# A change to a kernel

A Trainium2 kernel in raw Bass. Each change is traced through the code before it is run; then its result is given, and at the end why.

## The inputs

From the reference program:

~~~python
kernel_name = 'mk_recurrent_d2_jaxref_r4_41cfc6'
~~~

The reference program's inputs, by name, type and shape:

~~~text
L0_attn_x: float32 [4, 1024, 256]
L0_attn_qkv_w: float32 [256, 768]
L0_attn_qkv_b: float32 [768]
L0_attn_proj_w: float32 [256, 256]
L0_attn_proj_b: float32 [256]
L0_attn_rel_bias: float32 [127, 16]
L0_ffn_w_router: float32 [256, 32]
L0_ffn_w_gate: float32 [32, 256, 256]
L0_ffn_w_up: float32 [32, 256, 256]
L0_ffn_w_down: float32 [32, 256, 256]
L1_attn_Wq: float32 [256, 256]
L1_attn_bq: float32 [256]
L1_attn_Wk: float32 [256, 256]
L1_attn_bk: float32 [256]
L1_attn_Wv: float32 [256, 256]
L1_attn_bv: float32 [256]
L1_ffn_Wg: float32 [256, 8]
L1_ffn_bg: float32 [8]
L1_ffn_W1: float32 [8, 256, 1024]
L1_ffn_b1: float32 [8, 1024]
L1_ffn_W2: float32 [8, 1024, 256]
L1_ffn_b2: float32 [8, 256]
~~~

## The kernel

This version passes the check below. Parts that the changes do not touch are left out, as marked.

~~~python
import numpy as np
import concourse.bass as bass
from concourse import mybir
F32 = mybir.dt.float32
I32 = mybir.dt.int32
ALU = mybir.AluOpType
ACT = mybir.ActivationFunctionType
AX = mybir.AxisListType
P = 128
BATCH, SEQ, D = 4, 1024, 256
T = BATCH * SEQ
NT = T // P
# ... lines 13 to 15 left out
HD = D // HEADS
PAIRS = HEADS // 2
E0, F0 = 32, 256
CAP = -(-5 * T // (4 * E0))
SLOTS0 = E0 * CAP
E1, F1, TOPK = 8, 1024, 2
PAIR_SLOTS, SINGLE_SLOTS = T * TOPK // (2 * P), E1
SLOT_TILES = [2] * PAIR_SLOTS + [1] * SINGLE_SLOTS
SLOT_AT = [sum(SLOT_TILES[:n]) for n in range(len(SLOT_TILES))]
NSLOT = len(SLOT_TILES)
TILES1 = sum(SLOT_TILES)
# ... lines 27 to 29 left out
UNIT_EPS, TOPK_EPS = 1e-8, 1e-8
CONST_COLS = {}
def constants():
    p = np.arange(P)
    parts = [
        ("ident", np.eye(P)),
        ("before", (p[:, None] < p[None, :])),
        ("upto", (p[:, None] <= p[None, :])),
        ("ones", np.ones((P, P))),
        ("head_scale", np.stack([(p // HD % 2 == e) * HD ** -0.5 for e in range(2)], 1)),
# ... lines 40 to 46 stand in the diff
    at = 0
# ... lines 48 to 50 left out
    const = np.concatenate([a for _, a in parts], 1).astype(np.float32)
# ... lines 52 to 65 left out
    def wait_ge(self, sem, value):
        if self.seen.get(sem, 0) < value:
            self.engine.wait_ge(sem, value)
            self.seen[sem] = value
# ... lines 70 to 72 left out
    def step(self):
        self.n += 1
        return 1
class Use:
    def __init__(self, bank, before, filled, emptied):
        self.bank, self.before, self.filled, self.emptied = bank, before, filled, emptied
class Banks:
    def __init__(self):
        self.fills, self.frees, self.use = [0] * 8, [0] * 8, {}
    def take(self, item, bank, frees=1):
        before = self.frees[bank]
        self.fills[bank] += 1
        self.frees[bank] += frees
        self.use[item] = Use(bank, before, self.fills[bank], self.frees[bank])
GT = 4 * CAP // P
GROUP = 4
UNITS, UW, UT, SR, PR0, STEPS = NT // 2, 4, 2 * P, 2, 3, 2 * NT
FIRST_TILES = 7
RR, TILES0, ROWS_AT_ONCE = 4, SLOTS0 // P, 8
FIRST_EXPERT_STEP = 8
POOL_STEPS = [*range(9), *range(50, STEPS)]
QUARTERS = NT // 4
# ... lines 95 to 99 left out
    def add(what, *at):
        item = (what, *at)
        plan.append(item)
        if what in ("q", "v", "pturn", "oturn", "proj", "rows", "down"):
            banks.take(item, bank_of("misc"))
        elif what == "k":
            banks.take(item, bank_of("misc"), 2)
        elif what == "gu":
            banks.take(item, bank_of("gu"))
        elif what == "score":
            banks.take(item, at[0] % 2)
        elif what == "pv":
            banks.take((*item, 0), 6)
            banks.take((*item, 1), 7)
        elif what == "turn":
            layer, g = at
            for t in range(g, g + 8, 2):
                banks.take(("turn", layer, t // 2), (4, 5)[(t // 2) % 2])
        elif what == "logits0" and at[0] in (8, 24):
            banks.take(("logits0", at[0] // 16), 6 + at[0] // 16)
        elif what == "route0_count":
            for i in range(2):
                banks.take(("before0", i), 4 + i)
                banks.take(("total0", i), 6 + i)
        elif what == "route0_sum":
            banks.take(item, 4)
        elif what == "fold":
            for n in range(3):
                for c in range(KD):
                    banks.take(("wf", n, c), c)
            banks.take(("bf",), 2)
        elif what == "route1":
            banks.take(item, 4)
    def routing():
        for what in ("best", "hot", "count", "put", "rows", "sum", "known", "get", "gate"):
# ... lines 135 to 191 left out
    route, ffn, combine = routing(), experts(), combination()
# ... lines 193 to 206 left out
    for what in "qkv":
# ... lines 208 to 228 left out
    for _ in combine:
        pass
    return plan
CH = 2 * P
CHUNKS, PER_BATCH = T // CH, SEQ // CH
QQ, KK, VV = 0, 1, 2
HR, FIRST_H_BANK = 3, 2
WR = 3
# ... lines 237 to 243 stand in the diff
        item = (what, *at)
        plan.append(item)
        if what == "spectra":
            for n in (KK, VV, QQ):
                turns["spectra"] += 1
                banks.take(("spectra", at[0], n), turns["spectra"] % 2)
        elif what == "nyq_count":
            banks.take(("nyq_upto",), 2)
            banks.take(("nyq_total",), 3)
        elif what == "route1_count":
            banks.take(("before1",), 4)
            banks.take(("total1",), 5)
        elif what == "nyq_turn":
            banks.take(item, 6)
        elif what in ("rows_of", "inverse"):
            banks.take(item, 7)
        elif what == "xg_turn":
            banks.take(item, 6)
        elif what == "w1":
            if at[0] == 0:
                for c in range(HR):
                    banks.take((*item, c), FIRST_H_BANK + c)
        elif what == "w2":
            banks.take(item, 5)
# ... lines 268 to 273 left out
    add("magnitudes", 0)
# ... lines 275 to 280 stand in the diff
    for n in range(2):
        add("load_rows1", n)
    add("nyq_turn")
    add("spectra", 2)
# ... lines 285 to 296 stand in the diff
            add("spectra", ch + 2)
        if ch < CHUNKS:
            add("bind", ch)
        add("w2", n)
        if ch + 1 < CHUNKS:
# ... lines 302 to 312 stand in the diff
    top, SBUF_END = [16512], 229344
    def place(name, shape, dtype=F32):
        size = 4
        for n in shape[1:]:
            size *= n
        t = nc.alloc_sbuf_tensor_at(name, list(shape), dtype, offset=top[0])
        top[0] += -(-size // 32) * 32
        assert top[0] <= SBUF_END, (name, top[0])
        return t
    def dram(name, shape):
        return nc.dram_tensor(name, shape, F32, kind="Internal").ap()
    signal = nc.alloc_semaphore
# ... lines 325 to 328 left out
    use = banks.use
    full = [signal(f"bank{b}_full") for b in range(8)]
# ... lines 331 to 355 stand in the diff
    rstd = place("rstd", [P, NT])
# ... lines 357 to 365 left out
    persistent_top = top[0]
    X = place("X", [P, NT, D])
    xn_base = top[0]
    XN = place("XN", [P, NT, D])
    after_xn = top[0]
    XT = place("XT", [P, NT // 2, KD, 2 * P])
    s_base = top[0]
    S = place("S", [P, NT, D])
# ... lines 374 to 387 left out
    top[0] = s_base + FIRST_TILES * D * 4
# ... lines 389 to 399 left out
    top[0] = l0_work
# ... lines 401 to 415 left out
    top[0] = after_ot
    got0 = place("got0", [P, 2, 4, D])
    top[0] = persistent_top
# ... lines 419 to 430 left out
    top[0] = prob_base
# ... lines 432 to 436 left out
    top[0] = s_base
# ... lines 438 to 440 left out
    hot1 = place("hot1", [P, TOPK, NT, E1])
# ... lines 442 to 445 left out
    best1 = place("best1", [P, TOPK, NT])
    first1 = place("first1", [P, NT])
    sum1 = place("sum1", [P, NT])
# ... lines 449 to 456 left out
    owner = place("owner", [P, 2, NSLOT, E1])
# ... lines 458 to 463 stand in the diff
    hot_tile = place("hot_tile", [P, 2, ROWS_AT_ONCE, TILES1])
# ... lines 465 to 471 stand in the diff
    assert top[0] <= qkv_w_top
    top[0] = qkv_w_top
# ... lines 474 to 486 left out
    s1 = place("s1", [P, 2, 2, D])
    KF = KF1
    top[0] = persistent_top
    WE = place("WE", [P, WR, WEXP])
    assert top[0] <= after_xn
    W1 = [WE[:, i, 0:KD * F1].rearrange("p (k n) -> p k n", k=KD) for i in range(WR)]
    W2 = [WE[:, i, KD * F1:KD * F1 + KF * D].rearrange("p (c n) -> p c n", c=KF) for i in range(WR)]
# ... lines 494 to 514 stand in the diff
    router0_in, qkv_w_in, attn_in = signal("router0_in"), signal("qkv_w_in"), signal("attn_in")
    router1_in, dft_in = signal("router1_in"), signal("dft_in")
    wn_in = [signal(f"wn{n}_in") for n in range(3)]
# ... lines 518 to 520 left out
    route, count_ready, reset_ready = signal("route"), signal("count_ready"), signal("reset_ready")
# ... lines 522 to 539 left out
    x1_saved, xn_saved = signal("x1_saved"), signal("xn_saved")
# ... lines 541 to 545 left out
    wf_in, inv_in, s1_saved = signal("wf_in"), signal("inv_in"), [signal(f"s1_{i}_saved") for i in range(2)]
# ... lines 547 to 550 left out
    weight1_ready, owner_ready = signal("weight1_ready"), signal("owner_ready")
# ... lines 552 to 554 left out
# ... lines 555 to 585 stand in the diff
# ... lines 586 to 588 left out
        def turn(layer, g):
            w.wait_ge(const_in, 16)
            for pair in range(g // 2, g // 2 + 4):
                u = use["turn", layer, pair]
                fill_from(u)
                out_v = PS[:, u.bank, :].rearrange("p (k n) -> p k n", k=KD)
# ... lines 595 to 866 left out
    def vector(e):
        w = Waits(e)
        step, nyq_n, inv_n, bind_n = Count(), Count(), Count(), Count()
# ... lines 870 to 897 left out
        def over_experts(v, n_e):
            return v.unsqueeze(2).to_broadcast([P, NT, n_e])
        def over_tiles(v, n_e):
            return v.unsqueeze(1).to_broadcast([P, NT, n_e])
        def routed():
            w.wait_ge(route, step.n)
# ... lines 904 to 942 left out
        for what, *at in plan0:
# ... lines 944 to 1027 left out
            elif what == "q_bias":
                w.wait_ge(attn_in, 96)
                w.wait_ge(const_in, 16)
                for half in range(2):
                    m = e.tensor_scalar(q_bias[:, half, :], qkv_b[:, 0:KD], C["head_scale"][:, half:half + 1], None,
                                        ALU.mult)
                m.then_inc(q_bias_ready, 1)
            elif what == "k":
                unit, = at
# ... lines 1037 to 1043 stand in the diff
                for c in range(KD):
# ... lines 1045 to 1049 left out
            elif what == "v":
                unit, = at
                i = unit % 2
# ... lines 1053 to 1059 stand in the diff
                split = "p (r e h) -> p r e h"
                for w2 in range(2):
                    rows = slice(64 * w2, 64 * w2 + 64)
                    for half in range(2):
                        src = PS[rows, u.bank, :].rearrange(split, e=2, h=HD)[:, :, half, :]
                        bias = v_bias[rows, :, :].rearrange("p j n -> p (j n)").rearrange(split, e=2, h=HD)[:, :, half, :]
# ... lines 1066 to 1084 left out
            elif what == "pv":
# ... lines 1086 to 1097 left out
                for half in range(2):
                    rows = slice(64 * half, 64 * half + 64)
                    for c in range(KD):
# ... lines 1101 to 1105 left out
                        if half:
                            m.then_inc(free[6 + c], 1)
            elif what == "proj":
# ... lines 1109 to 1114 stand in the diff
                e.tensor_tensor(S[:, t, :], PS[:, u.bank, 0:D], proj_b[:, :], ALU.add).then_inc(free[u.bank], 1)
# ... lines 1116 to 1158 left out
        for what, *at in plan1:
# ... lines 1160 to 1229 left out
            elif what == "route1_slots":
# ... lines 1231 to 1270 left out
                for k in range(TOPK):
                    routed()
                    e.tensor_tensor(tmp1[:, :, :], both1[:, :, :], hot1[:, k, :, :], ALU.mult).then_inc(route, step.step())
                    routed()
# ... lines 1275 to 1280 stand in the diff
                routed()
                e.tensor_copy(tile_f[:, :, :], tile_i[:, :, :]).then_inc(route, step.step())
# ... lines 1283 to 1288 stand in the diff
                        route, step.step())
                e.tensor_scalar(in_singles[:, :], C["slot_start"], singles[:, 0:1], None, ALU.is_ge).then_inc(
                    route, step.step())
                routed()
                e.tensor_reduce(owner_f[:, :, :], owner[:, :, :, :], AX.X, ALU.add).then_inc(route, step.step())
                routed()
                e.tensor_tensor(owner_f[:, 1, :], owner_f[:, 1, :], owner_f[:, 0, :], ALU.subtract).then_inc(
                    route, step.step())
                routed()
                e.tensor_tensor(owner_f[:, 1, :], owner_f[:, 1, :], in_singles[:, :], ALU.mult).then_inc(route, step.step())
# ... lines 1299 to 1309 left out
            elif what == "rows_of":
                w.wait_ge(rows_cut, 1)
                for i, (k, t) in enumerate(ROW_GROUPS):
                    some = slice(t, t + ROWS_AT_ONCE)
                    w.wait_ge(hot_used, i - 1)
                    e.tensor_tensor(hot_tile[:, i % 2, :, :],
                                    C["row_no"][:, 0:TILES1].unsqueeze(1).to_broadcast([P, ROWS_AT_ONCE, TILES1]),
                                    tile_f[:, k, some].unsqueeze(2).to_broadcast([P, ROWS_AT_ONCE, TILES1]),
                                    ALU.is_equal).then_inc(hot_tile_found, 1)
                    e.tensor_tensor(hot_row[:, i % 2, :, :],
                                    C["row_no"].unsqueeze(1).to_broadcast([P, ROWS_AT_ONCE, P]),
                                    in_tile[:, k, some].unsqueeze(2).to_broadcast([P, ROWS_AT_ONCE, P]),
                                    ALU.is_equal).then_inc(hot_row_ready, 1)
                u = use["rows_of",]
                filled_by(u)
# ... lines 1325 to 1351 stand in the diff
                mag = [MAG[:, i3, n, :] for n in range(3)]
                wide = [MAG[:, i3, n, :].unsqueeze(1).to_broadcast([P, 2, CH]) for n in range(3)]
# ... lines 1354 to 1360 left out
                e.reciprocal(mag[KK], mag[KK]).then_inc(inv_step, inv_n.step())
# ... lines 1362 to 1390 left out
                if ch >= 2:
                    u = use["inverse", ch - 2]
                    w.wait_ge(full[u.bank], u.filled)
                e.tensor_tensor(U[:, i, 0, :], PR[:, 1, 0, :], PR[:, 1, 1, :], ALU.add).then_inc(summed, 1)
# ... lines 1395 to 1423 stand in the diff
            w.wait_ge(full[u.bank], u.filled)
        for what, *at in plan0:
# ... lines 1426 to 1445 left out
            elif what == "q":
# ... lines 1447 to 1450 left out
                if unit >= 2:
                    last = use["score", UW * (unit - 1) - 1]
                    w.wait_ge(full[last.bank], last.filled)
                for c in range(KD):
                    src = PS[:, u.bank, c * UT:(c + 1) * UT].rearrange("p (w q) -> p w q", w=UW)
                    for half in range(2):
                        m = e.activation(Q2[:, unit % 2, c, :, half, :], src, ACT.Identity,
                                         bias=q_bias[:, half, c:c + 1], scale=C["head_scale"][:, half:half + 1])
                m.then_inc(free[u.bank], 1)
            elif what == "k":
                unit, = at
# ... lines 1462 to 1468 stand in the diff
                for c in range(KD):
                    src = PS[:, u.bank, c * UT:(c + 1) * UT].rearrange("p (w q) -> p w q", w=UW)
                    for g in range(2):
                        rows = slice(32 * g, 32 * g + 32)
                        m = e.activation(KB[rows, c, :, g, :], src[rows], ACT.Identity,
                                         bias=qkv_b[rows, KD + c:KD + c + 1], scale=1.0)
# ... lines 1475 to 1562 left out
        for what, *at in plan1:
# ... lines 1564 to 1607 left out
            elif what == "w1":
# ... lines 1609 to 1613 left out
                else:
                    last = use["w2", n - 2]
                    w.wait_ge(full[last.bank], last.filled)
                for c in range(KF):
# ... lines 1618 to 1634 stand in the diff
# ... lines 1635 to 1637 left out
            if n >= RR:
                u = use["rows", n - RR]
                w.wait_ge(full[u.bank], u.filled)
            e.indirect_dma_start(
# ... lines 1642 to 1650 stand in the diff
            if what == "route0_rows":
# ... lines 1652 to 1658 stand in the diff
# ... lines 1659 to 1680 left out
            elif what == "mix_gather":
# ... lines 1682 to 1687 left out
                for j in range(4):
                    t = 4 * q + j
                    e.indirect_dma_start(
                        out=got0[:, q % 2, j, :], out_offset=None, in_=result0,
                        in_offset=bass.IndirectOffsetOnAxis(ap=slot_get[:, t:t + 1], axis=0), bounds_check=SLOTS0 - 1,
                        oob_is_err=False).then_inc(got_in[q % 2], 16)
        for what, *at in plan1:
            if what == "spectra":
                ch, = at
                w.wait_ge(squared, ch + 1)
                if ch < 3:
                    w.wait_ge(x1_ready, QUARTERS)
                else:
                    w.wait_ge(q_scaled, ch - 2)
# ... lines 1702 to 1711 stand in the diff
            elif what == "load_rows1":
                n, = at
# ... lines 1714 to 1722 stand in the diff
                        out=xg[:, n % XR, j, :], out_offset=None, in_=xn_dram,
                        in_offset=bass.IndirectOffsetOnAxis(ap=token_of[:, tile:tile + 1], axis=0), bounds_check=T - 1,
# ... lines 1725 to 1739 stand in the diff
            if ex >= 2:
                u = use["gu", ex - 2, 1]
                w.wait_ge(full[u.bank], u.filled)
            for n, name in enumerate(("w_gate", "w_up")):
                e.dma_start(wgt0[:, ex % 2, n, :, :], a[name][ex].rearrange("(k p) n -> p k n", p=P)).then_inc(gu_in[ex % 2], 16)
        def load_down(ex):
            if ex >= 2:
                u = use["down", ex - 2]
                w.wait_ge(full[u.bank], u.filled)
# ... lines 1749 to 1767 left out
        for what, *at in plan0:
# ... lines 1769 to 1781 left out
            elif what == "x_again":
                for i in range(2):
                    w.wait_ge(y0_out[i], 16 * E0)
                for q in range(QUARTERS):
                    e.dma_start(X[:, 4 * q:4 * q + 4, :], x_view[:, 4 * q:4 * q + 4, :]).then_inc(x_in[q], 16)
            elif what == "norm" and at[0] == 0:
                g = at[1]
                w.wait_ge(ln_xn, g + 8)
                e.dma_start(xn0_view[:, g:g + 8, :], XN[:, g:g + 8, :]).then_inc(xn0_saved, 16)
# ... lines 1791 to 1805 stand in the diff
                w.wait_ge(full[u.bank], u.filled)
# ... lines 1807 to 1817 left out
            elif what == "inverse":
# ... lines 1819 to 1826 stand in the diff
                if n < WR:
                    wait_x_free(w)
                else:
                    last = use["w2", n - WR]
                    w.wait_ge(free[last.bank], last.emptied)
                expert = e.value_load(slot_expert[0:1, n:n + 1], min_val=0, max_val=E1 - 1)
                e.dma_start(WE[:, n % WR, :], a["experts1"][bass.ds(expert, 1), :, :].rearrange("o p n -> (o p) n")).then_inc(
                    we_in[n % WR], 16)
            elif what == "load_xs":
# ... lines 1836 to 1852 stand in the diff
# ... lines 1853 to 1889 left out
~~~

## The check

Each version is built for the chip and then run in the instruction-level simulator with its race detector on. The run must end, and the outputs must be finite and agree with the reference within bounds. A version can fail by a data race, a semaphore race, a deadlock, NaN or inf, wrong values, a read of memory that it has not written, or a refusal by the build. The simulator fills memory that was never written with NaN and refuses most reads of bytes that still belong to an earlier tile. The race detector takes semaphore waits and drains, with what follows from them, as order. Queue order serves between TensorE's matmuls and transposes, except in the row-tile case below; on another engine it does not order a compute instruction's write after an earlier compute instruction's read, whatever the distance. It also counts as data races, when nothing orders them, two engines on one PSUM bank and 32-partition quadrant, reads included; two matmuls from different row tiles of one tiling mode into one bank and quadrant; and two Pool instructions in which different Q7 cores both read or both write the same 16 partitions, the cores being counted from each operand's start partition. A wait on an engine's compute instruction covers its earlier compute instructions. Most reads of SBUF or PSUM bytes last written under another tensor's name are refused, padding included.

## Change 1, to the kernel above

~~~diff
--- before.py
+++ after.py
@@ -40,7 +40,7 @@
         ("iota0", np.tile(np.arange(E0), (P, 1))),
         ("iota0_low", np.tile(np.arange(E0) - E0, (P, 1))),
         ("iota1_low", np.tile(np.arange(E1) - E1, (P, 1))),
-        ("result_row", (np.arange(TOPK * NT) * P)[None, :] + p[:, None] + 1),
+        ("token", (np.arange(NT) * P)[None, :] + p[:, None] + 1),
         ("row_no", np.tile(np.arange(P), (P, 1))),
         ("slot_start", np.tile(np.array(SLOT_AT) * P, (P, 1))),
     ]
@@ -237,7 +237,13 @@
 XR = 3
 YR = 6
 ROW_GROUPS = [(k, t) for t in range(0, NT, ROWS_AT_ONCE) for k in range(TOPK)]
+DX = D + E1
 XS_AT = CHUNKS + 3
+IN_ORDER = XS_AT + 2
+FINAL_AT = IN_ORDER + 3
+PASS_AT_ONCE = 4
+FR, SR1 = 2, 3
+NO_ROW = 2 * T
 def schedule1(banks):
     plan, turns = [], {"spectra": 0}
     def add(what, *at):
@@ -275,6 +281,7 @@
     add("nyq_running")
     add("route1_count")
     add("route1_slots")
+    add("route1_weights")
     for n in range(WR):
         add("load_weights", n)
     add("rows_of")
@@ -285,12 +292,23 @@
     add("bind", 0)
     add("magnitudes", 1)
     add("route1_rest")
+    add("load_sums", 0)
     add("xg_turn", 0)
+    unfinished = list(range(IN_ORDER, NSLOT))
     for n in range(NSLOT):
         ch = n + 1
         if n + 2 < NSLOT:
             add("load_rows1", n + 2)
+        passing = range(QUARTERS)[PASS_AT_ONCE * (n - IN_ORDER):][:PASS_AT_ONCE] if n >= IN_ORDER else ()
+        for q in passing:
+            add("load_pass", q)
         add("w1", n)
+        for q in passing:
+            add("pass", q)
+        if n >= FINAL_AT:
+            for _ in range(2):
+                if unfinished and unfinished[0] < n:
+                    add("final", unfinished.pop(0))
         if n + 1 < NSLOT:
             add("xg_turn", n + 1)
         if ch + 2 < CHUNKS:
@@ -302,11 +320,17 @@
             add("magnitudes", ch + 1)
         if ch - 1 < CHUNKS:
             add("inverse", ch - 1)
+        for q in passing:
+            add("store_pass", q)
         add("y1_out", n)
+        if n + 1 < NSLOT:
+            add("load_sums", n + 1)
         if n + WR < NSLOT:
             add("load_weights", n + WR)
         if n == XS_AT:
             add("load_xs")
+    for n in unfinished:
+        add("final", n)
     add("last")
     return plan
 def build(nc, a, out):
@@ -331,25 +355,24 @@
     free = [signal(f"bank{b}_free") for b in range(8)]
     xn0_dram, result0 = dram("xn0_dram", (T, D)), dram("result0", (SLOTS0, D))
     xn0_view = xn0_dram.rearrange("(t p) d -> p t d", p=P)
-    xn_dram, result1 = dram("xn_dram", (T, D)), dram("result1", (TOPK * T, D))
+    xn_dram, sums = dram("xn_dram", (T, DX)), dram("sums", (T, D))
     wf_dram = dram("wf_dram", (P, 3 * KD * (D + 1)))
-    x1_dram, s1_dram = dram("x1_dram", (T, D)), dram("s1_dram", (T, D))
+    xs_dram = dram("xs_dram", (T, 2 * D))
     x_view = a["x"].rearrange("(t p) d -> p t d", p=P)
-    x1_view = x1_dram.rearrange("(t p) d -> p t d", p=P)
+    xs_view = xs_dram.rearrange("(t p) (h d) -> p h t d", p=P, h=2)
+    x1_view = xs_view[:, 0, :, :]
     xn_view = xn_dram.rearrange("(t p) d -> p t d", p=P)
-    s1_view = s1_dram.rearrange("(t p) d -> p t d", p=P)
     out_view = out.rearrange("(t p) d -> p t d", p=P)
-    result_view = result1.rearrange("(k t p) d -> p k t d", k=TOPK, p=P)
+    sums_view = sums.rearrange("(t p) d -> p t d", p=P)
     const = place("const", [P, CONSTS[0].shape[1]])
     C = {n: const[:, lo:hi] for n, (lo, hi) in CONST_COLS.items()}
     ident = C["ident"]
     gate_eff = place("gate_eff", [P, NT])
     token0_of = place("token0_of", [P, TILES0], I32)
     slot_get = place("slot_get", [P, NT], I32)
-    slot1 = place("slot1", [P, TOPK, NT], I32)
-    weight1 = place("weight1", [P, TOPK, NT])
     token_of = place("token_of", [P, TILES1], I32)
-    result_of = place("result_of", [P, TILES1], I32)
+    sum_to = place("sum_to", [P, TILES1], I32)
+    out_to = place("out_to", [P, TILES1], I32)
     slot_expert = place("slot_expert", [1, NSLOT], I32)
     stats = place("stats", [P, NT, 6])
     mean_var = place("mean_var", [P, NT, 2])
@@ -458,6 +481,10 @@
     owner_f = place("owner_f", [P, 2, NSLOT])
     in_singles = place("in_singles", [P, NSLOT])
     slot_f = place("slot_f", [P, TOPK, NT])
+    slot1 = place("slot1", [P, TOPK, NT], I32)
+    weight1 = place("weight1", [P, TOPK, NT])
+    number1 = place("number1", [P, TOPK, NT])
+    weight_of = place("weight_of", [P, 2, NT, E1])
     tile_i = place("tile_i", [P, TOPK, NT], I32)
     tile_f = place("tile_f", [P, TOPK, NT])
     in_tile = place("in_tile", [P, TOPK, NT])
@@ -465,7 +492,9 @@
     hot_row = place("hot_row", [P, 2, ROWS_AT_ONCE, P])
     row_v = place("row_v", [P, TILES1])
     row_empty = place("row_empty", [P, TILES1])
+    row_later = place("row_later", [P, TILES1])
     row_token = place("row_token", [P, TILES1])
+    row_to = place("row_to", [P, 2, TILES1])
     assert top[0] <= work
     top[0] = work
     Wf = place("Wf", [P, 3, KD, NB])
@@ -494,21 +523,26 @@
     b1 = [WE[:, i, KD * F1 + KF * D:KD * F1 + KF * D + KF] for i in range(WR)]
     b2 = [WE[:, i, WEXP - D:WEXP] for i in range(WR)]
     top[0] = persistent_top + -(-4 * WR * WEXP // 32) * 32
-    xg = place("xg", [P, XR, 2, D])
+    xg = place("xg", [P, XR, 2, DX])
     xgT = place("xgT", [P, 2, KD, 2 * P])
+    chosen = place("chosen", [P, NSLOT, E1])
+    part_w = place("part_w", [P, 2, 2, E1])
+    slot_w = place("slot_w", [P, 2, 2])
     assert top[0] <= after_xn
     top[0] = s_base
     hT = place("hT", [P, 2, KF, 2 * P])
     y1 = place("y1", [P, YR, 2, D])
+    so_far = place("so_far", [P, 2, 2, D])
     assert top[0] <= work
     top[0] = after_xn
     xs = [place(f"xs{q}", [P, 2, 4, D]) for q in range(QUARTERS // 2)]
     assert top[0] <= s_base
     top[0] = work
     xs += [place(f"xs{q}", [P, 2, 4, D]) for q in range(QUARTERS // 2, QUARTERS)]
-    top[0] = persistent_top
-    both = [place(f"both{q}", [P, TOPK, 4, D]) for q in range(QUARTERS)]
-    assert top[0] <= after_xn
+    sums_of = place("sums_of", [P, PASS_AT_ONCE, 4, D])
+    gate_of = place("gate_of", [P, 4, D])
+    xs_of = place("xs_of", [P, SR1, 2, 2 * D])
+    fin = place("fin", [P, FR, 2, D])
     const_in = signal("const_in")
     x_in = [signal(f"x{q}_in") for q in range(QUARTERS)]
     filled = signal("pool_filled")
@@ -555,31 +589,35 @@
     h_full, gelu_done = signal("h_full"), signal("gelu_done")
     rows_cut, hot_tile_found, hot_tile_ready = signal("rows_cut"), signal("hot_tile_found"), signal("hot_tile_ready")
     hot_row_ready, hot_used = signal("hot_row_ready"), signal("hot_used")
-    row_step, rows_ready = signal("row_step"), signal("rows_ready")
+    row_step, rows_ready, number_step = signal("row_step"), signal("rows_ready"), signal("number_step")
     we_in = [signal(f"weights{i}_in") for i in range(WR)]
     xg_in = [signal(f"xg{i}_in") for i in range(XR)]
-    y1_out = [signal(f"y1_{i}_out") for i in range(YR)]
-    both_in = [signal(f"both{q}_in") for q in range(QUARTERS)]
-    weighed, mixed1, gated1, scaled1, out_ready = (signal("weighed"), signal("mixed1"), signal("gated1"),
-                                                   signal("scaled1"), signal("out_ready"))
-    stored = signal("stored")
+    y1_out = signal("y1_out")
+    sums_zeroed, weights_saved = signal("sums_zeroed"), signal("weights_saved")
+    weight_step, chosen_ready, slot_w_step, y_biased, y_summed = (signal("weight_step"), signal("chosen_ready"),
+                                                                  signal("slot_w_step"), signal("y_biased"), signal("y_summed"))
+    so_far_in = [signal(f"so_far{i}_in") for i in range(2)]
+    gated_pass, gate_step, pass_ready, pass_stored = (signal("gated_pass"), signal("gate_step"), signal("pass_ready"),
+                                                      signal("pass_stored"))
+    xs_of_in = [signal(f"xs_of{i}_in") for i in range(SR1)]
+    gated_fin, fin_step, fin_ready = signal("gated_fin"), signal("fin_step"), signal("fin_ready")
+    stored = [signal(f"stored{i}") for i in range(FR)]
     def wait_x_free(w):
         w.wait_ge(x1_saved, 16 * QUARTERS)
         w.wait_ge(xn_saved, 16 * (NT // 8))
         last = use["turn", 1, NT // 2 - 1]
         w.wait_ge(full[last.bank], last.filled)
     def wait_rows_known(w):
-        w.wait_ge(rows_ready, 2)
-        w.wait_ge(weight1_ready, TOPK)
+        w.wait_ge(rows_ready, 3)
+        w.wait_ge(weights_saved, 16)
+        w.wait_ge(chosen_ready, 1)
     def wait_attn1_end(w):
         for i in range(2):
             w.wait_ge(s1_saved[i], 16 * (CHUNKS // 2))
         w.wait_ge(ran, 2 * CHUNKS)
         w.wait_ge(summed, 2 * CHUNKS)
-    def wait_experts_read(w):
-        for n in (NSLOT - 2, NSLOT - 1):
-            u = use["w2", n]
-            w.wait_ge(full[u.bank], u.filled)
+    def wait_sums(w, n):
+        w.wait_ge(y1_out, 16 * sum(SLOT_TILES[:n + 1]))
     def tensor(e):
         w = Waits(e)
         def fill_from(u):
@@ -1037,7 +1075,7 @@
                 u = use["k", unit]
                 filled_by(u)
                 w.wait_ge(attn_in, 96)
-                w.wait_ge(filled, 2)
+                w.wait_ge(filled, 3)
                 if unit:
                     last = use["score", UW * unit - 1]
                     w.wait_ge(full[last.bank], last.filled)
@@ -1053,7 +1091,7 @@
                 u = use["v", unit]
                 filled_by(u)
                 w.wait_ge(attn_in, 96)
-                w.wait_ge(filled, 5)
+                w.wait_ge(filled, 6)
                 if unit >= 2:
                     last = use["pv", 2 * (unit - 2) + 1, 1]
                     w.wait_ge(full[last.bank], last.filled)
@@ -1109,6 +1147,7 @@
                 t, = at
                 u = use["proj", t]
                 filled_by(u)
+                w.wait_ge(sums_zeroed, 16)
                 if t >= FIRST_TILES:
                     w.wait_ge(gate_ready, 1)
                     w.wait_ge(rows0_known, 1)
@@ -1275,6 +1314,8 @@
                     e.tensor_reduce(slot_f[:, k, :], tmp1[:, :, :], AX.X, ALU.add).then_inc(route, step.step())
                 routed()
                 e.tensor_copy(slot1[:, :, :], slot_f[:, :, :]).then_inc(slot1_ready, 1)
+                for k in range(TOPK):
+                    e.tensor_tensor(number1[:, k, :], slot_f[:, k, :], slot_f[:, 1 - k, :], ALU.is_gt).then_inc(number_step, 1)
                 w.wait_ge(slot1_ready, 1)
                 e.tensor_scalar(tile_i[:, :, :], slot1[:, :, :], P.bit_length() - 1, None, ALU.logical_shift_right).then_inc(
                     route, step.step())
@@ -1283,6 +1324,10 @@
                 routed()
                 e.scalar_tensor_tensor(out=in_tile[:, :, :], in0=tile_f[:, :, :], scalar=-float(P), in1=slot_f[:, :, :],
                                        op0=ALU.mult, op1=ALU.add).then_inc(rows_cut, 1)
+                w.wait_ge(number_step, TOPK)
+                e.scalar_tensor_tensor(out=number1[:, :, :], in0=number1[:, :, :], scalar=float(T),
+                                       in1=C["token"].unsqueeze(1).to_broadcast([P, TOPK, NT]), op0=ALU.mult,
+                                       op1=ALU.add).then_inc(rows_cut, 1)
                 for i in range(2):
                     e.tensor_tensor(owner[:, i, :, :], rows_end[:, i, :].unsqueeze(1).to_broadcast([P, NSLOT, E1]),
                                     C["slot_start"].unsqueeze(2).to_broadcast([P, NSLOT, E1]), ALU.is_le).then_inc(
@@ -1325,27 +1370,46 @@
                 e.tensor_copy(row_v[:, :], PS[:, u.bank, 0:TILES1]).then_inc(free[u.bank], 1)
                 w.wait_ge(free[u.bank], u.emptied)
                 e.tensor_scalar(row_empty[:, :], row_v[:, :], 0.5, None, ALU.is_lt).then_inc(row_step, 1)
+                w.wait_ge(row_step, 1)
                 e.tensor_scalar(row_v[:, :], row_v[:, :], 1.0, None, ALU.subtract).then_inc(row_step, 1)
                 w.wait_ge(row_step, 2)
-                e.tensor_scalar(row_token[:, :], row_v[:, :], float(T), -float(T), ALU.is_ge, ALU.mult).then_inc(row_step, 1)
-                e.scalar_tensor_tensor(out=row_empty[:, :], in0=row_empty[:, :], scalar=float(TOPK * T + 1), in1=row_v[:, :],
+                e.tensor_scalar(row_later[:, :], row_v[:, :], float(T), None, ALU.is_ge).then_inc(row_step, 1)
+                w.wait_ge(row_step, 3)
+                e.scalar_tensor_tensor(out=row_token[:, :], in0=row_later[:, :], scalar=-float(T), in1=row_v[:, :],
                                        op0=ALU.mult, op1=ALU.add).then_inc(row_step, 1)
                 w.wait_ge(row_step, 4)
-                e.tensor_tensor(row_token[:, :], row_token[:, :], row_v[:, :], ALU.add).then_inc(row_step, 1)
-                w.wait_ge(row_step, 5)
-                e.tensor_scalar(row_token[:, :], row_token[:, :], 0.0, None, ALU.max).then_inc(row_step, 1)
-                w.wait_ge(row_step, 6)
-                e.tensor_copy(token_of[:, :], row_token[:, :]).then_inc(rows_ready, 1)
-                e.tensor_copy(result_of[:, :], row_empty[:, :]).then_inc(rows_ready, 1)
+                e.scalar_tensor_tensor(out=row_to[:, 0, :], in0=row_empty[:, :], scalar=float(NO_ROW), in1=row_token[:, :],
+                                       op0=ALU.mult, op1=ALU.add).then_inc(row_step, 1)
+                e.tensor_scalar(row_later[:, :], row_later[:, :], -float(NO_ROW), float(NO_ROW), ALU.mult,
+                                ALU.add).then_inc(row_step, 1)
+                e.tensor_scalar(row_v[:, :], row_token[:, :], 0.0, None, ALU.max).then_inc(row_step, 1)
+                w.wait_ge(row_step, 7)
+                e.tensor_copy(token_of[:, :], row_v[:, :]).then_inc(rows_ready, 1)
+                e.tensor_copy(sum_to[:, :], row_to[:, 0, :]).then_inc(rows_ready, 1)
+                e.tensor_tensor(row_to[:, 1, :], row_later[:, :], row_v[:, :], ALU.add).then_inc(row_step, 1)
+                w.wait_ge(row_step, 8)
+                e.tensor_copy(out_to[:, :], row_to[:, 1, :]).then_inc(rows_ready, 1)
+            elif what == "route1_weights":
+                e.tensor_tensor(sum1[:, :], best1[:, 0, :], best1[:, 1, :], ALU.add).then_inc(route, step.step())
+                routed()
+                e.tensor_scalar(sum1[:, :], sum1[:, :], TOPK_EPS, None, ALU.add).then_inc(route, step.step())
+                routed()
+                e.reciprocal(sum1[:, :], sum1[:, :]).then_inc(route, step.step())
+                routed()
+                for k in range(TOPK):
+                    e.tensor_tensor(weight1[:, k, :], best1[:, k, :], sum1[:, :], ALU.mult).then_inc(weight_step, 1)
+                w.wait_ge(weight_step, 2)
+                for k in range(TOPK):
+                    e.tensor_tensor(weight_of[:, k, :, :], hot1[:, k, :, :], over_experts(weight1[:, k, :], E1),
+                                    ALU.mult).then_inc(weight_step, 1)
+                w.wait_ge(weight_step, 4)
+                e.tensor_tensor(weight_of[:, 0, :, :], weight_of[:, 0, :, :], weight_of[:, 1, :, :], ALU.add).then_inc(
+                    weight1_ready, 1)
             elif what == "route1_rest":
-                e.tensor_tensor(sum1[:, :], best1[:, 0, :], best1[:, 1, :], ALU.add).then_inc(route, step.step())
-                routed()
-                e.tensor_scalar(sum1[:, :], sum1[:, :], TOPK_EPS, None, ALU.add).then_inc(route, step.step())
-                routed()
-                e.reciprocal(sum1[:, :], sum1[:, :]).then_inc(route, step.step())
-                routed()
-                for k in range(TOPK):
-                    e.tensor_tensor(weight1[:, k, :], best1[:, k, :], sum1[:, :], ALU.mult).then_inc(weight1_ready, 1)
+                wait_x_free(w)
+                e.tensor_tensor(chosen[:, :, :], C["row_no"][:, 0:E1].unsqueeze(1).to_broadcast([P, NSLOT, E1]),
+                                owner_f[:, 0, :].unsqueeze(2).to_broadcast([P, NSLOT, E1]), ALU.is_equal).then_inc(
+                    chosen_ready, 1)
             elif what == "bind":
                 ch, = at
                 i3, i = ch % 3, ch % 2
@@ -1395,29 +1459,55 @@
                 e.tensor_tensor(U[:, i, 1, :], PR[:, 1, 2, :], PR[:, 1, 3, :], ALU.subtract).then_inc(summed, 1)
             elif what == "w2":
                 n, = at
-                u, tiles = use["w2", n], SLOT_TILES[n]
+                u, tiles, i = use["w2", n], SLOT_TILES[n], n % 2
+                w.wait_ge(xg_in[n % XR], 16 * sum(SLOT_TILES[n % XR:n + 1:XR]))
+                w.wait_ge(chosen_ready, 1)
+                if n >= 2:
+                    w.wait_ge(y_summed, sum(SLOT_TILES[:n - 1]))
+                e.tensor_tensor(part_w[:, i, 0:tiles, :], xg[:, n % XR, 0:tiles, D:DX],
+                                chosen[:, n, :].unsqueeze(1).to_broadcast([P, tiles, E1]), ALU.mult).then_inc(slot_w_step, 1)
+                w.wait_ge(slot_w_step, 2 * n + 1)
+                e.tensor_reduce(slot_w[:, i, 0:tiles], part_w[:, i, 0:tiles, :], AX.X, ALU.add).then_inc(slot_w_step, 1)
                 filled_by(u)
                 w.wait_ge(we_in[n % WR], 16 * (n // WR + 1))
-                if n < YR:
-                    wait_rows_known(w)
-                else:
-                    w.wait_ge(y1_out[n % YR], 16 * sum(SLOT_TILES[n % YR:n:YR]))
+                wait_rows_known(w)
+                if n >= YR:
+                    wait_sums(w, n - YR)
+                if n - YR >= IN_ORDER:
+                    w.wait_ge(fin_step, 2 * (n - YR - IN_ORDER) + 1)
                 e.tensor_tensor(y1[:, n % YR, 0:tiles, :], PS[:, u.bank, 0:tiles * D].rearrange("p (j d) -> p j d", d=D),
                                 b2[n % WR].unsqueeze(1).to_broadcast([P, tiles, D]), ALU.add).then_inc(free[u.bank], 1)
-            elif what == "last":
-                for q in range(QUARTERS):
-                    first, second = both[q][:, 0, :, :], both[q][:, 1, :, :]
-                    for j in range(4):
-                        t = 4 * q + j
-                        w.wait_ge(weighed, t + 1)
-                        m = e.scalar_tensor_tensor(out=first[:, j, :], in0=second[:, j, :], scalar=weight1[:, 1, t:t + 1],
-                                                   in1=first[:, j, :], op0=ALU.mult, op1=ALU.add)
-                    m.then_inc(mixed1, 1)
-                    w.wait_ge(gated1, q + 1)
-                    w.wait_ge(x_in[q], 64)
-                    e.tensor_tensor(first, first, xs[q][:, 1, :, :], ALU.mult).then_inc(scaled1, 1)
-                    w.wait_ge(scaled1, q + 1)
-                    e.tensor_tensor(xs[q][:, 0, :, :], xs[q][:, 0, :, :], first, ALU.add).then_inc(out_ready, 1)
+                w.wait_ge(free[u.bank], u.emptied)
+                w.wait_ge(slot_w_step, 2 * n + 2)
+                w.wait_ge(so_far_in[i], 16 * sum(SLOT_TILES[i:n + 1:2]))
+                for j in range(tiles):
+                    e.scalar_tensor_tensor(out=y1[:, n % YR, j, :], in0=y1[:, n % YR, j, :], scalar=slot_w[:, i, j:j + 1],
+                                           in1=so_far[:, i, j, :], op0=ALU.mult, op1=ALU.add).then_inc(y_summed, 1)
+            elif what == "pass":
+                q, = at
+                i = q % PASS_AT_ONCE
+                w.wait_ge(gated_pass, q + 1)
+                e.scalar_tensor_tensor(out=gate_of[:, :, :], in0=gate_of[:, :, :], scalar=1.0, in1=sums_of[:, i, :, :],
+                                       op0=ALU.add, op1=ALU.mult).then_inc(gate_step, 1)
+                w.wait_ge(gate_step, 2 * q + 1)
+                w.wait_ge(x_in[q], 80)
+                e.tensor_tensor(gate_of[:, :, :], gate_of[:, :, :], xs[q][:, 1, :, :], ALU.mult).then_inc(gate_step, 1)
+                w.wait_ge(gate_step, 2 * q + 2)
+                e.scalar_tensor_tensor(out=xs[q][:, 0, :, :], in0=gate_of[:, :, :], scalar=0.5, in1=xs[q][:, 0, :, :],
+                                       op0=ALU.mult, op1=ALU.add).then_inc(pass_ready, 1)
+            elif what == "final":
+                n, = at
+                nth, tiles, i, r = n - IN_ORDER, SLOT_TILES[n], n % FR, n % SR1
+                out_v = fin[:, i, 0:tiles, :]
+                w.wait_ge(gated_fin, nth + 1)
+                e.scalar_tensor_tensor(out=out_v, in0=out_v, scalar=1.0, in1=y1[:, n % YR, 0:tiles, :], op0=ALU.add,
+                                       op1=ALU.mult).then_inc(fin_step, 1)
+                w.wait_ge(fin_step, 2 * nth + 1)
+                w.wait_ge(xs_of_in[r], 16 * sum(SLOT_TILES[IN_ORDER + (n - IN_ORDER) % SR1:n + 1:SR1]))
+                e.tensor_tensor(out_v, out_v, xs_of[:, r, 0:tiles, D:2 * D], ALU.mult).then_inc(fin_step, 1)
+                w.wait_ge(fin_step, 2 * nth + 2)
+                e.scalar_tensor_tensor(out=out_v, in0=out_v, scalar=0.5, in1=xs_of[:, r, 0:tiles, 0:D], op0=ALU.mult,
+                                       op1=ALU.add).then_inc(fin_ready, 1)
     def scalar(e):
         w = Waits(e)
         def filled_by(u):
@@ -1462,7 +1552,7 @@
                 u = use["k", unit]
                 filled_by(u)
                 w.wait_ge(attn_in, 96)
-                w.wait_ge(filled, 2)
+                w.wait_ge(filled, 3)
                 if unit:
                     last = use["score", UW * unit - 1]
                     w.wait_ge(full[last.bank], last.filled)
@@ -1618,17 +1708,20 @@
                     w.wait_ge(h_full, KF * n + c + 1)
                     e.activation(hT[:, n % 2, c, 0:rows], PS[:, FIRST_H_BANK + (KF * n + c) % HR, 0:rows],
                                  ACT.Gelu_apprx_tanh, bias=b1[n % WR][:, c:c + 1], scale=1.0).then_inc(gelu_done, 1)
-            elif what == "last":
-                w.wait_ge(weight1_ready, 2)
-                for q in range(QUARTERS):
-                    w.wait_ge(both_in[q], 32)
-                    first = both[q][:, 0, :, :]
-                    for j in range(4):
-                        t = 4 * q + j
-                        e.activation(first[:, j, :], first[:, j, :], ACT.Identity, bias=0.0,
-                                     scale=weight1[:, 0, t:t + 1]).then_inc(weighed, 1)
-                    w.wait_ge(mixed1, q + 1)
-                    e.activation(first, first, ACT.Silu).then_inc(gated1, 1)
+            elif what == "pass":
+                q, = at
+                i = q % PASS_AT_ONCE
+                w.wait_ge(x_in[q], 80)
+                w.wait_ge(pass_ready, q)
+                wait_attn1_end(w)
+                e.activation(gate_of[:, :, :], sums_of[:, i, :, :], ACT.Tanh, bias=0.0, scale=0.5).then_inc(gated_pass, 1)
+            elif what == "final":
+                n, = at
+                i, nth = n % FR, n - IN_ORDER
+                w.wait_ge(y_summed, sum(SLOT_TILES[:n + 1]))
+                w.wait_ge(stored[i], 16 * sum(SLOT_TILES[IN_ORDER + (n - IN_ORDER) % FR:n:FR]))
+                e.activation(fin[:, i, 0:SLOT_TILES[n], :], y1[:, n % YR, 0:SLOT_TILES[n], :], ACT.Tanh, bias=0.0,
+                             scale=0.5).then_inc(gated_fin, 1)
     def gpsimd(e):
         w = Waits(e)
         def load_rows0(n):
@@ -1642,9 +1735,14 @@
                 out=rows0[:, n % RR, :], out_offset=None, in_=xn0_dram,
                 in_offset=bass.IndirectOffsetOnAxis(ap=token0_of[:, n:n + 1], axis=0), bounds_check=T - 1,
                 oob_is_err=False).then_inc(rows_in[n % RR], 16)
+        e.memset(S[:, 0, :], 0.0).then_inc(filled, 1)
+        w.wait_ge(filled, 1)
+        w.wait_ge(x_in[-1], 16)
+        e.dma_start(sums.rearrange("(p r) d -> p r d", p=P),
+                    S[:, 0:1, :].to_broadcast([P, NT, D])).then_inc(sums_zeroed, 16)
         e.memset(KB[:, :, :, :, :], 0.0).then_inc(filled, 1)
         e.memset(VB[:, :, :, :, :, :], 0.0).then_inc(filled, 1)
-        w.wait_ge(filled, 2)
+        w.wait_ge(filled, 3)
         e.memset(VB[0:64, :, :, :, 0, HD:HD + 1], 1.0).then_inc(filled, 1)
         e.memset(VB[64:128, :, :, :, 1, HD:HD + 1], 1.0).then_inc(filled, 2)
         for what, *at in plan0:
@@ -1652,7 +1750,7 @@
                 w.wait_ge(const_in, 16)
                 for i in range(NT // ROWS_AT_ONCE):
                     w.wait_ge(hot_tile0_found, i + 1)
-                    numbers = C["result_row"][:, i * ROWS_AT_ONCE:(i + 1) * ROWS_AT_ONCE]
+                    numbers = C["token"][:, i * ROWS_AT_ONCE:(i + 1) * ROWS_AT_ONCE]
                     some = slice(i * ROWS_AT_ONCE, (i + 1) * ROWS_AT_ONCE)
                     e.tensor_tensor(hot_tile0[:, some, :], hot_tile0[:, some, :],
                                     numbers.unsqueeze(2).to_broadcast([P, ROWS_AT_ONCE, TILES0]), ALU.mult).then_inc(
@@ -1702,10 +1800,10 @@
                 e.tensor_tensor(MAG[:, ch % 3, :, :], SQ[:, ch % 2, :, 0, :], SQ[:, ch % 2, :, 1, :], ALU.add).then_inc(
                     mag_ready, 1)
             elif what == "rows_of":
-                w.wait_ge(const_in, 16)
+                w.wait_ge(rows_cut, 2)
                 for i, (k, t) in enumerate(ROW_GROUPS):
                     w.wait_ge(hot_tile_found, i + 1)
-                    numbers = C["result_row"][:, k * NT + t:k * NT + t + ROWS_AT_ONCE]
+                    numbers = number1[:, k, t:t + ROWS_AT_ONCE]
                     e.tensor_tensor(hot_tile[:, i % 2, :, :], hot_tile[:, i % 2, :, :],
                                     numbers.unsqueeze(2).to_broadcast([P, ROWS_AT_ONCE, TILES1]), ALU.mult).then_inc(
                         hot_tile_ready, 1)
@@ -1714,9 +1812,11 @@
                 w.wait_ge(rows_ready, 1)
                 if n < XR:
                     wait_x_free(w)
+                    w.wait_ge(weights_saved, 16)
                 else:
                     last = use["xg_turn", n - XR]
                     w.wait_ge(full[last.bank], last.filled)
+                    w.wait_ge(slot_w_step, 2 * (n - XR) + 1)
                 for j in range(SLOT_TILES[n]):
                     tile = SLOT_AT[n] + j
                     e.indirect_dma_start(
@@ -1725,15 +1825,59 @@
                         oob_is_err=False).then_inc(xg_in[n % XR], 16)
             elif what == "y1_out":
                 n, = at
-                u = use["w2", n]
-                w.wait_ge(free[u.bank], u.emptied)
-                w.wait_ge(rows_ready, 2)
+                w.wait_ge(rows_ready, 3)
+                w.wait_ge(y_summed, sum(SLOT_TILES[:n + 1]))
+                if n >= IN_ORDER:
+                    for q in range(min(PASS_AT_ONCE * (n + 1 - IN_ORDER), QUARTERS)):
+                        w.wait_ge(x_in[q], 80)
                 for j in range(SLOT_TILES[n]):
                     tile = SLOT_AT[n] + j
                     e.indirect_dma_start(
-                        out=result1, out_offset=bass.IndirectOffsetOnAxis(ap=result_of[:, tile:tile + 1], axis=0),
-                        in_=y1[:, n % YR, j, :], in_offset=None, bounds_check=TOPK * T - 1,
-                        oob_is_err=False).then_inc(y1_out[n % YR], 16)
+                        out=sums, out_offset=bass.IndirectOffsetOnAxis(ap=sum_to[:, tile:tile + 1], axis=0),
+                        in_=y1[:, n % YR, j, :], in_offset=None, bounds_check=T - 1,
+                        oob_is_err=False).then_inc(y1_out, 16)
+            elif what == "load_sums":
+                n, = at
+                w.wait_ge(rows_ready, 1)
+                w.wait_ge(sums_zeroed, 16)
+                if n:
+                    wait_sums(w, n - 1)
+                else:
+                    wait_rows_known(w)
+                if n >= 2:
+                    w.wait_ge(y_summed, sum(SLOT_TILES[:n - 1]))
+                for j in range(SLOT_TILES[n]):
+                    tile = SLOT_AT[n] + j
+                    e.indirect_dma_start(
+                        out=so_far[:, n % 2, j, :], out_offset=None, in_=sums,
+                        in_offset=bass.IndirectOffsetOnAxis(ap=token_of[:, tile:tile + 1], axis=0), bounds_check=T - 1,
+                        oob_is_err=False).then_inc(so_far_in[n % 2], 16)
+                if n >= IN_ORDER:
+                    r = n % SR1
+                    wait_attn1_end(w)
+                    w.wait_ge(x1_saved, 16 * QUARTERS)
+                    if n - SR1 >= IN_ORDER:
+                        w.wait_ge(fin_ready, n - SR1 - IN_ORDER + 1)
+                    for j in range(SLOT_TILES[n]):
+                        tile = SLOT_AT[n] + j
+                        e.indirect_dma_start(
+                            out=xs_of[:, r, j, :], out_offset=None, in_=xs_dram,
+                            in_offset=bass.IndirectOffsetOnAxis(ap=token_of[:, tile:tile + 1], axis=0), bounds_check=T - 1,
+                            oob_is_err=False).then_inc(xs_of_in[r], 16)
+            elif what == "final":
+                n, = at
+                i = n % FR
+                w.wait_ge(fin_ready, n - IN_ORDER + 1)
+                w.wait_ge(pass_stored, 16 * QUARTERS)
+                w.wait_ge(rows_ready, 3)
+                for j in range(SLOT_TILES[n]):
+                    tile = SLOT_AT[n] + j
+                    e.indirect_dma_start(
+                        out=out, out_offset=bass.IndirectOffsetOnAxis(ap=out_to[:, tile:tile + 1], axis=0),
+                        in_=fin[:, i, j, :], in_offset=None, bounds_check=T - 1, oob_is_err=False).then_inc(stored[i], 16)
+            elif what == "last":
+                for i in range(FR):
+                    w.wait_ge(stored[i], 16 * sum(t for n, t in enumerate(SLOT_TILES) if n >= IN_ORDER and n % FR == i))
     def sync(e):
         w = Waits(e)
         def load_gate_up(ex):
@@ -1791,15 +1935,15 @@
             elif what == "norm":
                 g = at[1]
                 w.wait_ge(ln_xn, NT + g + 8)
-                e.dma_start(xn_view[:, g:g + 8, :], XN[:, g:g + 8, :]).then_inc(xn_saved, 16)
+                e.dma_start(xn_view[:, g:g + 8, 0:D], XN[:, g:g + 8, :]).then_inc(xn_saved, 16)
             elif what == "mix_add":
                 q, = at
                 w.wait_ge(x1_ready, q + 1)
                 e.dma_start(x1_view[:, 4 * q:4 * q + 4, :], X[:, 4 * q:4 * q + 4, :]).then_inc(x1_saved, 16)
         def load_xs(q):
             four = slice(4 * q, 4 * q + 4)
-            e.dma_start(xs[q][:, 0, :, :], x1_view[:, four, :]).then_inc(x_in[q], 16)
-            e.dma_start(xs[q][:, 1, :, :], s1_view[:, four, :]).then_inc(x_in[q], 16)
+            for half in range(2):
+                e.dma_start(xs[q][:, half, :, :], xs_view[:, half, four, :]).then_inc(x_in[q], 16)
         for what, *at in plan1:
             if what == "layer1_first":
                 u = use["v", UNITS - 1]
@@ -1819,8 +1963,10 @@
                 ch, = at
                 u = use["inverse", ch]
                 w.wait_ge(free[u.bank], u.emptied)
-                e.dma_start(s1_dram[ch * CH:(ch + 1) * CH, :].rearrange("(t p) d -> p t d", p=P),
-                            s1[:, ch % 2, :, :]).then_inc(s1_saved[ch % 2], 16)
+                e.dma_start(xs_view[:, 1, 2 * ch:2 * ch + 2, :], s1[:, ch % 2, :, :]).then_inc(s1_saved[ch % 2], 16)
+            elif what == "route1_weights":
+                w.wait_ge(weight1_ready, 1)
+                e.dma_start(xn_view[:, :, D:DX], weight_of[:, 0, :, :]).then_inc(weights_saved, 16)
             elif what == "load_weights":
                 n, = at
                 w.wait_ge(owner_ready, 1)
@@ -1836,17 +1982,20 @@
                 wait_attn1_end(w)
                 for q in range(QUARTERS):
                     load_xs(q)
+            elif what == "load_pass":
+                q, = at
+                wait_attn1_end(w)
+                wait_sums(w, IN_ORDER - 1 + q // PASS_AT_ONCE)
+                if q >= PASS_AT_ONCE:
+                    w.wait_ge(pass_ready, q - PASS_AT_ONCE + 1)
+                e.dma_start(sums_of[:, q % PASS_AT_ONCE, :, :], sums_view[:, 4 * q:4 * q + 4, :]).then_inc(
+                    x_in[q], 16)
+            elif what == "store_pass":
+                q, = at
+                w.wait_ge(pass_ready, q + 1)
+                e.dma_start(out_view[:, 4 * q:4 * q + 4, :], xs[q][:, 0, :, :]).then_inc(pass_stored, 16)
             elif what == "last":
-                for i in range(YR):
-                    w.wait_ge(y1_out[i], 16 * sum(SLOT_TILES[i::YR]))
-                wait_experts_read(w)
-                for q in range(QUARTERS):
-                    for k in range(TOPK):
-                        e.dma_start(both[q][:, k, :, :], result_view[:, k, 4 * q:4 * q + 4, :]).then_inc(both_in[q], 16)
-                for q in range(QUARTERS):
-                    w.wait_ge(out_ready, q + 1)
-                    e.dma_start(out_view[:, 4 * q:4 * q + 4, :], xs[q][:, 0, :, :]).then_inc(stored, 16)
-                w.wait_ge(stored, 16 * QUARTERS)
+                w.wait_ge(pass_stored, 16 * QUARTERS)
     with nc.Block() as block:
         block.tensor(tensor)
         block.vector(vector)
~~~

### Trace

1. Hunks in order.
- Constants: `result_row` (64 columns) becomes `token` (32 columns).
- Plan: `DX`=264, `IN_ORDER`=21, `FINAL_AT`=24, with `route1_weights`, `load_sums`, `load_pass`, `pass`, `final` and `store_pass`.
- DRAM: `sums`, `xs_dram` and a wider `xn_dram`.
- SBUF: `sum_to`, `out_to`, the moved `slot1` and `weight1`, `number1`, `weight_of`, `row_later`, `row_to`, `chosen`, `part_w`, `slot_w`, `so_far`, `sums_of`, `gate_of`, `xs_of`, `fin`.
- Semaphores: a single `y1_out`, `y_summed`, `slot_w_step`, `so_far_in`, `pass_*`, `fin_*`, `stored[2]`.
- `filled` waits go 2→3 and 5→6. `proj` gains a wait on `sums_zeroed`.
- Vector, scalar, Pool and sync bodies are rewritten for weighted running sums and output by pass and final.

2. Numbers. T=4096, NT=32, 32 pair slots plus 8 singles, NSLOT=40, TILES1=72, CHUNKS=16, QUARTERS=8. Passes run at n=21 (q 0..3) and n=22 (q 4..7). At n=23 the slice is empty.

3. Space from `persistent_top`: WE 3·4360·4=52320, xg 6336, xgT 4096, chosen 1280, part_w 128, slot_w 32. The sum is 64192, within the 65536 of X and XN. From `s_base`: hT 16384, y1 12288, so_far 4096, exactly 32768, the size of S. `work` itself is in omitted lines.
Above `work`: xs 32768, sums_of 16384, gate_of 4096, xs_of 12288, fin 4096, in all 69632. The printed persistent tensors end at 16512+5760=22272. With X, XN, XT and S the base is 153344, so the end is 222976 against 229344. That leaves 6368 for lines 357-365. This total, and that of the routing area, cannot be closed.

4. Zeroing `sums`. Pool memsets `S[:, 0, :]`, waits `filled` 1, and the DMA broadcasts it into 4096 rows. Could `proj` overwrite S[:,0] early? `w.wait_ge(sums_zeroed, 16)` stands before its write. `filled` runs 1, 2, 3, then 4 and 6, so 3 covers KB and VB and 6 covers the ones columns.

5. Row numbers. `number1` is (slot_f[k] > slot_f[1-k])·4096 + token. A first visit decodes to row_v 0..4095, a later one to 4096..8191.
- Empty: row_v=-1, later=0, row_token=-1, sum_to=8191 (skipped), token_of=0, out_to=8192 (skipped).
- Later: row_later becomes 0, so out_to is the token.
- First: out_to=8192+token (skipped).

`row_step` runs 1,2,3,4, then 5,6,7, then 8, with waits at 1,2,3,4,7,8. The `row_v` overwrite and the in-place `row_later` write follow the wait at 4, which covers their reader. Pool reads `number1` after `rows_cut` 2, which only the in-place scaling raises.

6. Weights. `weight_step` 2 precedes the products and 4 the in-place add; `weight1_ready` then lets sync store columns D:DX. Gathers wait `weights_saved` 16 and `wait_x_free`, so all 264 columns are written. `chosen` compares `owner_f[:, 0, :]` with 0..7. Whether index 0 holds the final expert number lies in lines 1299-1309, which are left out.
Are routing tensors overwritten early by hT, y1 or so_far? `wait_rows_known` demands rows_ready 3, weights_saved and chosen_ready, covering the last readers. It precedes y1 and `load_sums` 0; the hT branch for n<2 is omitted.

7. `w2`. n=0: slot_w_step 1 and 2; n=1: 3 and 4; n=39: 79 and 80. Each in-engine read after write has its wait, as needed, since the Trainium skill's VectorE page says the pipeline drain does not make a same-engine read-after-write safe. part_w at n is rewritten after n-1 waited for 2n. slot_w is guarded by y_summed through n-2. xg refill for n waits the turn and `slot_w_step` 2(n-3)+1, the Vector reader. The bank copy is awaited by `free[u.bank]` before y1 is updated in place.

8. Running sums. `load_sums(n)` waits all scatters through n-1, and `y1_out(n)` waits y_summed(n), which needs so_far_in. Can the shared `y1_out` be met by a mix of slots? No: slot n's scatters are issued only after `load_sums(n)` saw the full count for n-1. The two DMAs of a slot are waited for as a total, matching the Trainium skill's DMA page, where only the full increment proves landing. Tokens inside one slot are unique, and a token's two experts use different slots.

9. Pass. `x_in[q]`: 16 for X, 16 for x_again, 32 for xs, 16 for sums, total 80. q 0..3 read sums after slot 20, and y1_out(21) waits for them; q 4..7 read after slot 21, and y1_out(22) waits for all. `sums_of` reuse waits pass_ready q-3; `gate_of` reuse waits pass_ready q. The arithmetic is (tanh(s/2)+1)·s·s1·0.5+x1, the same as silu(s)·s1+x1.

10. Is there a cycle at n=21,22? Sync load_pass(4) needs y1_out(21), hence Vector w2(21), which follows pass 0..3; those need scalar and x_in, already issued. Scalar pass(4) waits for that load. load_weights(24) was queued before it. No cycle.

11. Is there a cycle through xs_of? load_sums(24), at the end of iteration 23, waits fin_ready 1, which comes from final(21) in iteration 24. Its Vector and scalar parts need w1(24). Rows for 24 were loaded in iteration 22 and weights in iteration 21, and xs_of(21) in load_sums(21). Pool is not needed while it waits. load_sums(25) waits final(22), also iteration 24; load_sums(26) waits final(23) in iteration 25; load_sums(27) waits final(24). From there final(n-1) runs in iteration n. At the end, final(38) is in iteration 39 and final(39) after the loop.

12. Final buffers. xs_of_in slices start at 21+(n-21)%3, matching n%3. fin: n=23 waits stored[1] for slot 21, n=24 stored[0] for slot 22. y1 at n=27 waits wait_sums(21) and fin_step 1; final(21) was placed at n=24. Pool waits `pass_stored` 128 before it scatters to `out`, so a later visit in slots 21..39 lands last. Tokens finished before 21 keep the pass value. `last` waits both stored totals.

13. Overlay on attention buffers: sums_of is written by sync, gate_of by scalar and xs_of by Pool, each after `wait_attn1_end`; fin follows on scalar. All new DMAs touch only SBUF and DRAM, and Pool touches no PSUM.

14. No fault is met in the printed lines. The riskiest access is the sums read by `load_pass` against later scatters; `w.wait_ge(x_in[q], 80)` in `y1_out` closes it. What remains is the omitted meaning of `owner_f[:, 0, :]` and the space behind omitted placements. A pass is expected.

Verdict before the run: it passes the check (chance of passing: 77 in 100).

### Result

The version passed the check.

## Why change 1 passed

A near version failed with a data race:

~~~text
RaceCondition: Single-core race (core 0)
WRITE(hT_175) without proper synchronization with prior op READ(owner_f_137) which is DVE instruction #1119, but this WRITE is only synchronized with DVE instructions through #1118.
Prior Instruction I-6974 : DVE TensorTensor wait:S[xn_saved]>=64 out=[dt.float32@chosen_172_set:[[320, 128], [1, 320]]] in=[dt.float32@const_49_set+618:[[786, 128], [0, 40], [1, 8]], dt.float32@owner_f_137_set:[[80, 128], [1, 40], [0, 8]]] op=AluOpType.is_equal  update:S[chosen_ready]++1
[cut]
~~~

From that version to this one:

~~~diff
--- before.py
+++ after.py
@@ -611,4 +611,5 @@
         w.wait_ge(rows_ready, 3)
         w.wait_ge(weights_saved, 16)
+        w.wait_ge(chosen_ready, 1)
     def wait_attn1_end(w):
         for i in range(2):
~~~

The fragile spot is the overlay at `s_base`: `hT` is placed on bytes that earlier held routing tensors. This change adds a late reader of one of them. `route1_rest` builds `chosen` from `owner_f[:, 0, :]`, after `rows_of` and `route1_weights` in the plan.

In the near version `wait_rows_known` stopped at `rows_ready` 3 and `weights_saved` 16. Both can be reached before Vector runs that read. The message fits: the `hT_175` write is ordered with DVE only through #1118, while the `owner_f_137` read that writes `chosen_172` is #1119. The writer is likely the Gelu activation in `w1`; the message does not name it, and the wait in front of it for small n stands in left-out lines.

The passing version adds `w.wait_ge(chosen_ready, 1)`. The blamed instruction itself raises `chosen_ready`, so the wait orders the overwrite behind it. The rule comes from the check and the message: a write needs a wait that reaches the last reader of those bytes when that reader is on another engine. The Trainium skill's overview likewise calls unsynced access to the same memory by parallel engines a real hazard.

The trace in hindsight. The forecast was right. Step 6 decided it: it asks whether routing tensors are overwritten early by `hT` and closes it with `chosen_ready`. It does not single out the `chosen` instruction as the late reader of `owner_f`. 

Step 3 left two space totals open and step 6 left open the meaning of `owner_f[:, 0, :]` and the `hT` branch. The pass settles that the build found room and the values agree. The near run implies that the `hT` write depends on `wait_rows_known`, since one line there removed the race. Hardware behaviour: not run.

To carry over. When a change adds a compute instruction as a late reader of a scratch tensor whose bytes another tensor reuses, check that the shared wait before the reuse covers that reader, for example by a semaphore raised by that reader or by a later compute instruction of its engine, or by what follows from a wait on one.
